# A change to a kernel

A Trainium2 kernel in raw Bass. Each change is traced through the code before it is run; then its result is given, and at the end why.

## The inputs

From the reference program:

~~~python
kernel_name = 'mk_conv_attn_hybrid_d4_conv_nchw512_r4_017889'
~~~

The reference program's inputs, by name, type and shape:

~~~text
x: float32 [8, 128, 16, 16]
L0_conv_Wq: float32 [16, 128]
L0_conv_bq: float32 [16]
L0_conv_Wk: float32 [16, 128]
L0_conv_bk: float32 [16]
L0_conv_Wv: float32 [128, 128]
L0_conv_bv: float32 [128]
L0_conv_gamma: float32 [1]
L0_conv_Wf: float32 [128, 128]
L0_conv_bn_w: float32 [128]
L0_conv_bn_b: float32 [128]
L0_conv_bn_mean: float32 [128]
L0_conv_bn_var: float32 [128]
L1_conv_Wq: float32 [64, 128]
L1_conv_bq: float32 [64]
L1_conv_Wk: float32 [64, 128]
L1_conv_bk: float32 [64]
L1_conv_Wv: float32 [128, 128]
L1_conv_bv: float32 [128]
L1_conv_Ws: float32 [16, 128]
L1_conv_bs: float32 [16]
L1_conv_We: float32 [16, 128]
L1_conv_be: float32 [16]
L2_attn_Wq: float32 [128, 128]
L2_attn_bq: float32 [128]
L2_attn_Wk: float32 [128, 128]
L2_attn_bk: float32 [128]
L2_attn_Wv: float32 [128, 128]
L2_attn_bv: float32 [128]
L2_attn_Wo: float32 [128, 128]
L2_attn_bo: float32 [128]
L2_ffn_gate_w: float32 [128, 8]
L2_ffn_gate_b: float32 [8]
L2_ffn_w1: float32 [8, 128, 512]
L2_ffn_b1: float32 [8, 512]
L2_ffn_w2: float32 [8, 512, 128]
L2_ffn_b2: float32 [8, 128]
L3_attn_Wq: float32 [128, 128]
L3_attn_Wkv: float32 [128, 256]
L3_attn_Wo: float32 [128, 128]
L3_attn_bo: float32 [128]
L3_ffn_router_w: float32 [128, 8]
L3_ffn_w1: float32 [8, 128, 256]
L3_ffn_w2: float32 [8, 256, 128]
L3_ffn_w3: float32 [8, 128, 256]
~~~

## The kernel

This version passes the check below. Parts that the changes do not touch are left out, as marked.

~~~python
from contextlib import ExitStack
import numpy as np
import concourse.bass as bass
from concourse import mybir
F32 = mybir.dt.float32
F32R = mybir.dt.float32r
BF16 = mybir.dt.bfloat16
ALU = mybir.AluOpType
ACT = mybir.ActivationFunctionType
AX = mybir.AxisListType
P = 128
B = 8
N = 256
S = N // P
T = B * N
H, DH = 8, 16
KD = 16
QK1 = 64
E = 8
# ... lines 20 to 22 left out
CH = 512
NCH = T // CH
BLK = B * P
FREE_W = 2
FREE_ACC = 2
FREE_H = 3
FREE_Y = NCH + 1
BN_EPS = 1e-5
LN_EPS = 1e-5
# ... lines 32 to 46 left out
class Chain:
    def __init__(self, engine, sem):
        self.engine, self.sem, self.base, self.n, self.total = engine, sem, None, 0, 0
    def done(self, ins):
        ins.then_inc(self.sem, 1)
        self.n += 1
        return ins
    def wait(self):
        if self.base is None:
            self.engine.wait_ge(self.sem, self.total + self.n)
        else:
            self.engine.wait_ge(self.sem, self.base + self.n)
    def loop(self, i, per):
        self.total += self.n
        self.base, self.n, self.per = i * per + self.total, 0, per
# ... lines 62 to 65 left out
def build(nc, a, out):
    ctx = ExitStack()
    with ctx:
        def sb(name, shape, dt=F32):
            return ctx.enter_context(nc.sbuf_tensor(name, shape, dt))
        def sem(name):
            return ctx.enter_context(nc.semaphore(name))
        ps = ctx.enter_context(nc.psum_tensor("ps", [P, 8, CH], F32))
        def psb(bank):
            return ps[:, bank, :].bitcast(BF16)
        w = sb("w", [P, NPACK])
        def wc(name, lo=0, hi=None, rows=P):
            x, y = AT[name]
            return w[0:rows, x + lo:(y if hi is None else x + hi)]
        ident = wc("ident")
        identb = sb("identb", [P, P], BF16)
        t = sb("t", [P, S, B, P])
        halfs = sb("halfs", [P, B])
        stats = sb("stats", [P, S, B, 6])
        mv = sb("mv", [P, S, B, 2])
        var = sb("var", [P, S, B])
        rstd = sb("rstd", [P, S, B])
        xc = sb("xc", [P, S, B, P])
        lnT = sb("lnT", [P, S, BLK])
        xH = sb("xH", [P, T], F32R)
        xL = sb("xL", [P, T], F32R)
        acc = sb("acc", [P, T])
# ... lines 93 to 95 left out
        wv3H, wv3L = sb("wv3H", [P, P], F32R), sb("wv3L", [P, P], F32R)
# ... lines 97 to 105 left out
        s_rot = sem("rotated_ready")
# ... lines 107 to 132 left out
        chv, chp = Chain(None, dve_s), Chain(None, pool_s)
# ... lines 134 to 251 left out
        def _(act):
# ... lines 253 to 257 left out
            def exponentials(p, i):
                act.wait_ge(m["nm"], i + 1)
                for c in range(4):
                    act.activation(A0[:, p, c, :], bank(p, c // 2)[:, (c % 2) * N:(c % 2 + 1) * N], ACT.Exp,
                                   bias=nm0[:, p, c:c + 1], accum_out=sm0[:, p, c:c + 1]).then_inc(m["ex"], 1)
# ... lines 263 to 282 left out
        def _(dve):
# ... lines 284 to 300 left out
            def normalise(p, i):
                dve.wait_ge(m["ex"], 4 * i + 4)
                chv.done(dve.reciprocal(sm0[:, p, :], sm0[:, p, :]))
                chv.wait()
                dve.tensor_tensor(A0[:, p], A0[:, p], sm0[:, p, :, None].to_broadcast([P, 4, N]), ALU.mult).then_inc(m["an"], 1)
# ... lines 306 to 352 left out
        def ln_moments(dve, ch, halves, images=range(B)):
            for s in halves:
                for b in images:
                    k = dve.bn_stats(stats[:, s, b, :], t[:, s, b, :])
            ch.done(k)
            ch.wait()
            for s in halves:
                for b in images:
                    k = dve.bn_aggr(mv[:, s, b, :], stats[:, s, b, :])
            ch.done(k)
        def ln_variance(dve, ch, s):
            ch.wait()
            dve.tensor_scalar(var[:, s, :], mv[:, s, :, 1], LN_EPS, None, ALU.add).then_inc(ln["var"], 1)
        def ln_pool(pool, n, s):
            pool.wait_ge(ln["var"], S * n + s + 1)
            pool.tensor_tensor(rstd[:, s, :], var[:, s, :], halfs[:], ALU.pow).then_inc(ln["rst"], 1)
        def ln_apply(dve, n, s):
            dve.wait_ge(ln["rst"], S * n + s + 1)
            for b in range(B):
                k = dve.tensor_scalar(xc[:, s, b, :], t[:, s, b, :], mv[:, s, b, 0:1], rstd[:, s, b:b + 1], ALU.subtract, ALU.mult)
            k.then_inc(ln["nrm"], 1)
        def add_bias(pool, n, name, done):
            for s in range(S):
                pool.wait_ge(ln["nrm"], S * n + s + 1)
                ts = t[:, s]
                pool.tensor_tensor(ts, ts, wc(name)[:, None].to_broadcast([P, B, P]), ALU.add).then_inc(done, 1)
        def flat(banks):
            return banks.rearrange("p a b -> p (a b)")
        def ln_transposes(pe, n, done, s):
            pe.wait_ge(ln["nrm"], S * n + s + 1)
            for b in range(B):
                x = pe.transpose(ps[:, 2 * s + b // 4, (b % 4) * P:(b % 4 + 1) * P], xc[:, s, b, :], ident)
            x.then_inc(done, 1)
# ... lines 386 to 392 left out
        POOLS, PES = (1, 3, 4, 6, 7), (0, 2, 5)
# ... lines 394 to 399 left out
        def red_after(s, which, q):
            before = (2 * B - len(PES)) * s + B * which
# ... lines 402 to 463 left out
        def _(dve):
# ... lines 465 to 471 left out
            def rounds2(s, which, product, total):
                for q in range(B):
# ... lines 474 to 484 left out
                    else:
# ... lines 486 to 490 left out
                        chv.wait()
# ... lines 492 to 497 left out
            def centre(s):
# ... lines 499 to 501 left out
                chv.wait()
                dve.tensor_tensor(sc, sc, mx2[:, s][:, :, None].to_broadcast([P, B, B, H]), ALU.subtract).then_inc(m2["ep"], 1)
            def normalise(s):
                dve.wait_ge(m2["e"], s + 1)
                chv.done(dve.tensor_reduce(mx2[:, s], sc2[:, s].rearrange("p q k h -> p q h k"), AX.X, ALU.add))
                chv.wait()
                chv.done(dve.reciprocal(mx2[:, s], mx2[:, s]))
                chv.wait()
                dve.tensor_tensor(sc2[:, s], sc2[:, s], mx2[:, s][:, :, None].to_broadcast([P, B, B, H]), ALU.mult).then_inc(m2["pn"], 1)
                dve.wait_ge(m2["pn"], s + 1)
            def add(s):
                dve.wait_ge(m2["op"], s + 1)
                dve.wait_ge(m2["tbo"], s + 1)
                ts = t[:, s]
                dve.tensor_tensor(ts, ts, ps[:, FB2[s]:FB2[s] + 2, :].rearrange("p a (b c) -> p (a b) c", c=P), ALU.add).then_inc(m2["done"], 1)
# ... lines 517 to 536 left out
            ln_moments(dve, chv, [0])
            ln_variance(dve, chv, 0)
            ln_apply(dve, 1, 0)
# ... lines 540 to 545 stand in the diff
            hc = hid // P
            wcols = (n_up + 1) * hid
            n_bias = hc + 1 if layer == 0 else 0
# ... lines 549 to 558 left out
            bias = own(f"bias_{layer}", [P, 2, hc + 1])
            G = own(f"G_{layer}", [P, 2, T])
            hraw = own(f"hraw_{layer}", [P, 2, hc, CH])
            hH = own(f"hH_{layer}", [P, 2, hc, CH], F32R)
            hL = own(f"hL_{layer}", [P, 2, hc, CH], F32R)
            yg = own(f"yg_{layer}", [P, 2, CH])
            def rounds(engine):
                for k in range(2 * NCH):
                    yield 0, k, False
                with engine.Fori(1, E // 2 - 1) as j:
                    for k in range(2 * NCH):
# ... lines 570 to 579 stand in the diff
                def weights(j, p):
                    sp.wait_ge(z["split"], 2 * j + p + 1)
                    sp.dma_start(wraw[:, p, :], w_in[bass.ds(2 * j + p, 1)].rearrange("e p n -> p (e n)")).then_inc(zw[p][0], 16)
                def gates(j, p):
                    e = 2 * j + p
                    sp.wait_ge(z["yg"], NCH * e + 1)
                    for a_half in range(2):
                        c = slice(a_half * T // 2, (a_half + 1) * T // 2)
                        sp.dma_start(G[:, p, c], gd[layer][bass.ds(e, 1), c].to_broadcast([P, T // 2])).then_inc(zw[p][1 + a_half], 16)
                weights(0, 0)
                weights(0, 1)
                for s in range(S):
                    sp.wait_ge(gs["gT"], S * layer + s + 1)
                    sp.dma_start(gd[layer].rearrange("e (b s n) -> e b s n", b=B, s=S)[:, :, s, :],
                                 gT[:, s, :].rearrange("e (b n) -> e b n", b=B)).then_inc(gs["st"], 16)
                sp.wait_ge(gs["st"], 16 * S * (layer + 1))
                gates(0, 0)
                gates(0, 1)
                with sp.Fori(1, E // 2) as j:
                    for p in range(2):
                        weights(j, p)
# ... lines 601 to 607 stand in the diff
            @blk.gpsimd
            def _(pool):
                pool.sem_inc(z["split"], FREE_W)
                chp.engine = pool
                chp.done(pool.memset(cmp[:], 0.0))
# ... lines 613 to 619 stand in the diff
                lower(0, 0)
                if layer == 0:
                    for i, (name, wh, wl) in enumerate((("Wq3", wq3H, wq3L), ("Wk3", wk3H, wk3L), ("Wv3", wv3H, wv3L))):
                        pool.wait_ge(w3["h"], i + 1)
                        pool.tensor_tensor(wl[:], wc(name), wh[:].bitcast(F32), ALU.subtract).then_inc(w3["l"], 1)
                    pool.wait_ge(w3["h"], 4)
                    pool.tensor_tensor(wtmp[:], wc("Wo3"), wo3[:, 0], ALU.subtract).then_inc(w3["r"], 1)
# ... lines 627 to 642 stand in the diff
                if layer == 0:
                    for name, wh in (("Wq3", wq3H[:]), ("Wk3", wk3H[:]), ("Wv3", wv3H[:]), ("Wo3", wo3[:, 0])):
                        act.activation(wh, wc(name), ACT.Copy).then_inc(w3["h"], 1)
                if layer == 1:
                    for c in range(NCH):
                        act.wait_ge(fin["tp"], c + 1)
                        act.activation(acc[:, c * CH:(c + 1) * CH], ps[:, 4 + c, :], ACT.Copy).then_inc(fin["done"], 1)
                for s in range(S):
                    act.wait_ge(gs["ltp"], S * layer + s + 1)
                    act.activation(lnT[:, s, :], flat(ps[:, 2 * s:2 * s + 2, :]), ACT.Copy).then_inc(gs["lt"], 1)
                act.wait_ge(gs["ep"], layer + 1)
                act.activation(pg[:], lg[:], ACT.Exp).then_inc(gs["e"], 1)
                if layer == 0:
                    act.wait_ge(w3["r"], 1)
                    act.activation(wo3[:, 1], wtmp[:], ACT.Copy).then_inc(w3["h"], 1)
                act.preload_act_table(ACT.Gelu if layer == 0 else ACT.Silu)
# ... lines 659 to 669 stand in the diff
                        act.wait_ge(z["yp"], item - 1 + FREE_Y)
                        for h in range(hc):
                            act.wait_ge(z["hm"], item * hc + h + 1)
                            act.activation(hH[:, k % 2, h, :], hraw[:, k % 2, h, :], ACT.Copy).then_inc(z["hH"], 1)
                    if isinstance(j, int) and item == 0:
# ... lines 675 to 680 stand in the diff
                    for c in range(NCH):
                        for i in range(4):
                            x = pe.transpose(ps[:, 4 + c, i * P:(i + 1) * P], t[:, i % 2, 2 * c + i // 2, :], ident)
                        x.then_inc(fin["tp"], 1)
                LGB = 6
                for s in range(S):
                    ln_transposes(pe, nn, gs["ltp"], s)
                    if layer == 1 and s == 0:
                        pe.wait_ge(fin["done"], NCH)
# ... lines 690 to 696 left out
                def gates_transposed():
                    pe.wait_ge(gs["g"], layer + 1)
                    for s in range(S):
                        for b in range(B):
                            x = pe.transpose(ps[0:E, 4 + 2 * s + b // 4, (b % 4) * P:(b % 4 + 1) * P], lg[:, s * B + b, :], ident)
# ... lines 702 to 712 stand in the diff
                        for u in range(n_up):
                            at = u * hid + h * P
                            o = ps[:, n_up * h + u, :]
                            pe.matmul(o, wH[:, p, at:at + P], xa, start=True, stop=False)
# ... lines 717 to 724 stand in the diff
                    pe.wait_ge(z["hl"], 2 * (item + 1) + FREE_H)
                    for h in range(hc):
                        at = n_up * hid + h * P
                        o = ps[:, 4 + k % 2, :]
                        pe.matmul(o, wH[:, p, at:at + P], hH[:, k % 2, h, :], start=h == 0, stop=False)
                        pe.matmul(o, wH[:, p, at:at + P], hL[:, k % 2, h, :], start=False, stop=False)
# ... lines 731 to 753 stand in the diff
                half = hc // 2
                def upper(j, p):
# ... lines 756 to 766 stand in the diff
                    ln_variance(dve, chv, s)
                for s in halves:
                    ln_apply(dve, nn, s)
                upper(0, 0)
                for s in range(S):
# ... lines 772 to 774 left out
                    chv.wait()
                    dve.tensor_tensor(gate_feature_major(xL, s), lnv, gate_feature_major(xH, s).bitcast(F32), ALU.subtract).then_inc(gs["xl"], 1)
# ... lines 777 to 782 left out
                chv.wait()
                chv.done(dve.tensor_reduce(gmx[:], lg[:], AX.X, ALU.max))
                chv.wait()
                dve.tensor_tensor(lg[:], lg[:], gmx[:, :, None].to_broadcast([P, R, E]), ALU.subtract).then_inc(gs["ep"], 1)
                dve.wait_ge(gs["e"], layer + 1)
                chv.done(dve.tensor_reduce(gmx[:], pg[:], AX.X, ALU.add))
                chv.wait()
                chv.done(dve.reciprocal(gmx[:], gmx[:]))
                chv.wait()
                chv.done(dve.tensor_tensor(pg[:], pg[:], gmx[:, :, None].to_broadcast([P, R, E]), ALU.mult))
                chv.wait()
# ... lines 794 to 801 left out
                chv.wait()
                chv.done(dve.tensor_reduce(lg[:], cmp[:], AX.X, ALU.add))
                chv.wait()
# ... lines 805 to 807 left out
                else:
                    chv.done(k)
                    chv.wait()
                    chv.done(dve.tensor_reduce(gmx[:], lg[:], AX.X, ALU.add))
                    chv.wait()
                    chv.done(dve.reciprocal(gmx[:], gmx[:]))
                    chv.wait()
                    dve.tensor_tensor(lg[:], lg[:], gmx[:, :, None].to_broadcast([P, R, E]), ALU.mult).then_inc(gs["g"], 1)
# ... lines 816 to 827 stand in the diff
                    dve.wait_ge(z["acc"], item - 1 + FREE_ACC)
                    gsl = G[:, p, c * CH:(c + 1) * CH]
                    if layer == 0:
                        dve.scalar_tensor_tensor(yg[:, k % 2, :], ps[:, 4 + k % 2, :], bias[:, p, hc:hc + 1],
# ... lines 832 to 842 stand in the diff
                        for h in range(hc):
# ... lines 844 to 875 stand in the diff
        k3H, k3S = own("k3H", [P, 2, N], F32R), own("k3S", [P, 2, N], F32R)
        v3f = own("v3f", [P, B, S, P])
        v3r = own("v3r", [P, 2, S, P])
        vp3 = own("vp3", [P, B, S, H, 3, DH], BF16)
        mx3 = own("mx3", [P, H // 2, 2 * S])
        sm3 = own("sm3", [P, H // 2, 2 * S])
        smb3 = own("smb3", [P, H // 2, 2 * S], BF16)
        s3 = own("s3", [P, 2, 2 * S, N], BF16)
        p3 = own("p3", [P, 2, 2 * S, N], BF16)
        pT3 = own("pT3", [P, 2, 2, S, N], BF16)
# ... lines 886 to 892 stand in the diff
            for g in range(4):
                step(0, g, True)
            with engine.Fori(1, B - 2) as b:
# ... lines 896 to 908 left out
        def ahead(b, g, n):
            return (b, g + n) if g + n < 4 else (b + 1, g + n - 4)
        def by_head(x):
# ... lines 912 to 919 stand in the diff
                if b % 4 == 0:
                    pool.wait_ge(m3["vf"], b // 4 + 1)
                v, r = by_head(v3f[:, b]), by_head(v3r[:, b % 2])
                pool.tensor_copy(vp3[:, b, :, :, 0, :], v).then_inc(m3["v0"], 1)
                pool.wait_ge(m3["v0"], 2 * b + 1)
                pool.tensor_tensor(r, v, vp3[:, b, :, :, 0, :], ALU.subtract).then_inc(m3["vr"], 1)
                pool.wait_ge(m3["vr"], b + 1)
# ... lines 927 to 951 stand in the diff
                act.activation(dst[:, g, :], ps[:, bank, part * N:(part + 1) * N], ACT.Copy, scale=scale).then_inc(m3["pru"], 1)
            def rounded(b, g):
                i = 4 * b + g
                act.wait_ge(m3["sp"], i + 1)
                if not (isinstance(b, int) and i < 2):
                    act.wait_ge(m3["ex"], 4 * (i - 1))
                act.activation(s3[:, g % 2], ps[:, SB + 2 * (g % 2):SB + 2 * (g % 2) + 2, :].rearrange("p a (s n) -> p (a s) n", s=2), ACT.Copy).then_inc(m3["sb"], 1)
            def exponentials(b, g):
                i = 4 * b + g
                act.wait_ge(m3["sub"], 4 * i + 4)
                if not (isinstance(b, int) and i < 2):
                    act.wait_ge(m3["tp"], i - 1)
                for r in range(4):
                    act.activation(p3[:, g % 2, r, :], s3[:, g % 2, r, :], ACT.Exp, accum_out=sm3[:, g, r:r + 1]).then_inc(m3["ex"], 1)
            def evacuate(b, g):
                i = 4 * b + g
                act.wait_ge(m3["tp"], i + 1)
                if not (isinstance(b, int) and i < 2):
                    act.wait_ge(m3["op"], i - 1)
                act.activation(pT3[:, g % 2].rearrange("p h k n -> p (h k n)"), psb(TB), ACT.Copy).then_inc(m3["pt"], 1)
# ... lines 972 to 979 stand in the diff
            exponentials(0, 0)
# ... lines 981 to 987 stand in the diff
                if there(*ahead(b, g, 1)):
                    exponentials(*ahead(b, g, 1))
            images(act, step)
# ... lines 991 to 1001 stand in the diff
                    pe.wait_ge(m3["prl"], n)
                xa, xb = xH[:, bass.ds(b * N, N)], xL[:, bass.ds(b * N, N)]
                wh, wl = ((wq3H, wq3L), (wk3H, wk3L))[part]
                o, c = ps[:, bank, part * N:(part + 1) * N], slice(g * P, (g + 1) * P)
                pe.matmul(o, wh[:, c], xa, start=True, stop=False)
                pe.matmul(o, wh[:, c], xb, start=False, stop=False)
                pe.matmul(o, wl[:, c], xa, start=False, stop=True).then_inc(m3["prj"], 1)
            def scores(b, g):
                i = 4 * b + g
                if g % 2 == 0:
                    pe.wait_ge(m3["prl"], 4 * b + g + 2)
                if not (isinstance(b, int) and i < 2):
                    pe.wait_ge(m3["sb"], i - 1)
# ... lines 1015 to 1020 left out
                x.then_inc(m3["sp"], 1)
            def transposed(b, g):
                i = 4 * b + g
                pe.wait_ge(m3["p"], 4 * i + 4)
                if not (isinstance(b, int) and i == 0):
                    pe.wait_ge(m3["pt"], i)
                if g in (1, 2) and not (isinstance(b, int) and b == 0):
                    pe.wait_ge(m3["ot" if g == 1 else "done"], b)
                for h in range(2):
                    for kt in range(S):
                        for s in range(S):
                            x = pe.transpose(psb(TB)[:, ((h * S + kt) * S + s) * P:((h * S + kt) * S + s + 1) * P],
                                             p3[:, g % 2, h * S + s, kt * P:(kt + 1) * P], identb[:])
# ... lines 1034 to 1040 stand in the diff
                    pe.wait_ge(m3["o"], b)
                for h in (2 * g, 2 * g + 1):
                    for s in range(S):
# ... lines 1044 to 1048 left out
            def out_transposed(b):
# ... lines 1050 to 1052 left out
                x.then_inc(m3["otp"], 1)
            def final(b):
                pe.wait_ge(m3["ot"], b + 1)
                for s in range(S):
                    for i in range(3):
                        x = pe.matmul(ps[:, TB, s * P:(s + 1) * P], oT3[:, s * P:(s + 1) * P], wo3[:, i, :], start=i == 0, stop=i == 2)
# ... lines 1059 to 1073 stand in the diff
            scores(0, 1)
            project(*fragment(0, 0, 4))
            scores(0, 2)
            project(*fragment(0, 0, 5))
            def step(b, g, first):
                if there(*ahead(b, g, 3)):
                    scores(*ahead(b, g, 3))
                if not (first and g == 0):
                    values(*((b, g - 1) if g else (b - 1, 3)))
                if g == 1 and not first:
                    out_transposed(b - 1)
                if g == 2 and not first:
                    final(b - 1)
                transposed(b, g)
                if there(*fragment(b, g, 6)[:2]):
                    project(*fragment(b, g, 6))
            images(pe, step)
            values(B - 1, 3)
            out_transposed(B - 1)
            final(B - 1)
# ... lines 1094 to 1105 stand in the diff
                if part == 0:
                    x = dve.scalar_tensor_tensor(q3L[:, g, :], src, DH ** -0.5, q3H[:, g, :].bitcast(F32), ALU.mult, ALU.subtract)
                else:
                    x = dve.scalar_tensor_tensor(k3S[:, g, :], k3H[:, g, :].bitcast(F32), wc("kmask"), src, ALU.mult, ALU.add)
                x.then_inc(m3["prl"], 1)
            def centre(b, g):
                dve.wait_ge(m3["sb"], 4 * b + g + 1)
                chv.done(dve.tensor_reduce(mx3[:, g, :], s3[:, g % 2], AX.X, ALU.max))
# ... lines 1114 to 1131 stand in the diff
                    dve.wait_ge(m3["otp"], b)
                with nc.allow_low_precision(reason="the reference's output here is bfloat16; the sum itself is float32"):
                    dve.tensor_reduce(by_head(o3b[:]), ps[:, OB:OB + 2, 0:384].rearrange("p s (h a d) -> p s h d a", h=H, a=3),
                                      AX.X, ALU.add).then_inc(m3["o"], 1)
            def copy_out(b):
                dve.wait_ge(m3["otp"], b + 1)
                if not isinstance(b, int) or b > 0:
                    dve.wait_ge(m3["fp"], b)
                dve.tensor_copy(oT3[:], psb(TB)[:, 0:N]).then_inc(m3["ot"], 1)
            def add(b):
                dve.wait_ge(m3["tbo"], S)
                dve.wait_ge(m3["fp"], b + 1)
                tb = t[:, :, bass.ds(b, 1), :].rearrange("p s b c -> p s (b c)")
# ... lines 1145 to 1158 stand in the diff
                    gather(b - 1)
                if g == 1 and not first:
                    copy_out(b - 1)
                if g == 2 and not first:
                    add(b - 1)
            def count(b):
# ... lines 1165 to 1171 stand in the diff
            add(B - 1)
        experts(1, a["ex3"], 2, F3, "router3", None)
        room.close()
def _layout(inp):
# ... lines 1176 to 1184 left out
        return np.repeat(x.reshape(P, H, 1, DH), 2, axis=2).reshape(P, 2 * H * DH)
# ... lines 1186 to 1208 left out
    def down(x, hid):
        return x.reshape(E, hid // P, P, P).transpose(0, 2, 1, 3).reshape(E, P, hid)
# ... lines 1211 to 1224 left out
~~~

## The check

Each version is built for the chip and then run in the instruction-level simulator with its race detector on. The run must end, and the outputs must be finite and agree with the reference within bounds. A version can fail by a data race, a semaphore race, a deadlock, NaN or inf, wrong values, a read of memory that it has not written, or a refusal by the build. The simulator fills memory that was never written with NaN and refuses most reads of bytes that still belong to an earlier tile. The race detector takes semaphore waits and drains, with what follows from them, as order. Queue order serves between TensorE's matmuls and transposes, except in the row-tile case below; on another engine it does not order a compute instruction's write after an earlier compute instruction's read, whatever the distance. It also counts as data races, when nothing orders them, two engines on one PSUM bank and 32-partition quadrant, reads included; two matmuls from different row tiles of one tiling mode into one bank and quadrant; and two Pool instructions in which different Q7 cores both read or both write the same 16 partitions, the cores being counted from each operand's start partition. A wait on an engine's compute instruction covers its earlier compute instructions. Most reads of SBUF or PSUM bytes last written under another tensor's name are refused, padding included.

## Change 1, to the kernel above

~~~diff
--- before.py
+++ after.py
@@ -540,6 +540,38 @@
             add(1)
         gs = {n: sem("gate_" + n) for n in "ltp lt xl lgp ep e g gp gT st".split()}
         w3 = {n: sem("w3_" + n) for n in "h l r o".split()}
+        c3 = {n: sem("chunk3_" + n) for n in "var rst nrm tp xh xl".split()}
+        def pair(x, c):
+            return x[:, :, 2 * c:2 * c + 2]
+        def pair_variance(dve, ch, c):
+            ch.wait()
+            dve.tensor_scalar(pair(var, c), pair(mv, c)[:, :, :, 1], LN_EPS, None, ALU.add).then_inc(c3["var"], 1)
+        def pair_pool(pool, c):
+            pool.wait_ge(c3["var"], c + 1)
+            pool.tensor_tensor(pair(rstd, c), pair(var, c), halfs[:, 0:4].rearrange("p (s b) -> p s b", s=S), ALU.pow).then_inc(c3["rst"], 1)
+        def pair_apply(dve, c):
+            dve.wait_ge(c3["rst"], c + 1)
+            for s in range(S):
+                for b in (2 * c, 2 * c + 1):
+                    k = dve.tensor_scalar(xc[:, s, b, :], t[:, s, b, :], mv[:, s, b, 0:1], rstd[:, s, b:b + 1], ALU.subtract, ALU.mult)
+            k.then_inc(c3["nrm"], 1)
+        def pair_transposes(pe, c):
+            pe.wait_ge(c3["nrm"], c + 1)
+            for i in range(4):
+                x = pe.transpose(ps[:, 6 + c % 2, i * P:(i + 1) * P], xc[:, i % 2, 2 * c + i // 2, :], ident)
+            x.then_inc(c3["tp"], 1)
+        def pair_high(act, c):
+            act.wait_ge(c3["tp"], c + 1)
+            act.activation(xH[:, c * CH:(c + 1) * CH], ps[:, 6 + c % 2, :], ACT.Copy).then_inc(c3["xh"], 1)
+        def pair_low(dve, c):
+            dve.wait_ge(c3["xh"], c + 1)
+            cols = slice(c * CH, (c + 1) * CH)
+            dve.tensor_tensor(xL[:, cols], ps[:, 6 + c % 2, :], xH[:, cols].bitcast(F32), ALU.subtract).then_inc(c3["xl"], 1)
+        LAST_ORDER = ((0, 0), (0, 1), (1, 0), (1, 1), (0, 2), (0, 3), (1, 2), (1, 3))
+        def place(k, last):
+            return LAST_ORDER[k] if last else (k // NCH, k % NCH)
+        def summed(c):
+            return (E - 2) * NCH + LAST_ORDER.index((1, c)) + 1 + FREE_ACC
         def gate_feature_major(xT, s):
             return xT[:].rearrange("p (b s n) -> p b s n", b=B, s=S)[:, :, s, :]
         def experts(layer, w_in, n_up, hid, gate_w, gate_b):
@@ -570,10 +602,11 @@
                         yield j, k, False
                 for k in range(2 * NCH):
                     yield E // 2 - 1, k, True
+            SUMS = (6, 7, 0, 1)
             z = {n: sem(f"ex{layer}_" + n) for n in "split wH hp act hm hH hl yp yg acc".split()}
             zw = [[sem(f"ex{layer}_{n}{p}") for n in ("w", "ga", "gb")] for p in range(2)]
             fin = {n: sem(f"fin{layer}_" + n) for n in "tp done st".split()}
-            nn = 1 + 2 * layer
+            nn = 1 + layer
             blk = room.enter_context(nc.Block())
             @blk.sync
             def _(sp):
@@ -601,7 +634,7 @@
                         gates(j, p)
                 if layer == 1:
                     for c in range(NCH):
-                        sp.wait_ge(z["acc"], (E - 1) * NCH + c + 1 + FREE_ACC)
+                        sp.wait_ge(z["acc"], summed(c))
                         sp.dma_start(out.rearrange("b c n -> c b n")[:, 2 * c:2 * c + 2, :],
                                      acc[:, c * CH:(c + 1) * CH].rearrange("c (b n) -> c b n", b=2)).then_inc(fin["st"], 16)
                     sp.wait_ge(fin["st"], 16 * NCH)
@@ -613,7 +646,6 @@
                 for s in range(S):
                     if layer == 1 or s == 1:
                         ln_pool(pool, nn, s)
-                pool.sem_inc(z["acc"], FREE_ACC)
                 def lower(j, p):
                     pool.wait_ge(z["wH"], 2 * j + p + 1)
                     pool.tensor_tensor(wL[:, p, 0:wcols], wraw[:, p, 0:wcols], wH[:, p, 0:wcols].bitcast(F32), ALU.subtract).then_inc(z["split"], 1)
@@ -627,16 +659,13 @@
                     pool.wait_ge(w3["r"], 1)
                     pool.wait_ge(w3["h"], 5)
                     pool.tensor_tensor(wo3[:, 2], wtmp[:], wo3[:, 1], ALU.subtract).then_inc(w3["o"], 1)
-                if layer == 1:
-                    pool.wait_ge(fin["done"], NCH)
-                for j, k, last in rounds(pool):
-                    if k == 1:
-                        lower(j, 1)
-                    if k == NCH + 1 and not last:
-                        lower(j + 1, 0)
-                    c = k % NCH
-                    pool.wait_ge(z["yg"], 2 * NCH * j + k + 1 + FREE_Y)
-                    pool.tensor_tensor(acc[:, c * CH:(c + 1) * CH], acc[:, c * CH:(c + 1) * CH], yg[:, k % 2, :], ALU.add).then_inc(z["acc"], 1)
+                with pool.Fori(0, E // 2 - 1) as j:
+                    lower(j, 1)
+                    lower(j + 1, 0)
+                lower(E // 2 - 1, 1)
+                if layer == 0:
+                    pair_pool(pool, 0)
+                    pair_pool(pool, 1)
             @blk.scalar
             def _(act):
                 act.preload_act_table(ACT.Exp)
@@ -659,11 +688,18 @@
                 for j, k, last in rounds(act):
                     item = 2 * NCH * j + k
                     act.wait_ge(z["hl"], 2 * (item - 1) + FREE_H)
+                    def high(g):
+                        if g == 0:
+                            act.wait_ge(z["yp"], item - 1 + FREE_Y)
+                        act.wait_ge(z["act"], item * hc + 2 * g + 2)
+                        act.activation(hH[:, k % 2, 2 * g:2 * g + 2, :], hraw[:, k % 2, 2 * g:2 * g + 2, :], ACT.Copy).then_inc(z["hH"], 1)
                     for h in range(hc):
                         act.wait_ge(z["hp"], item * hc + h + 1)
                         if layer == 0:
                             act.activation(hraw[:, k % 2, h, :], ps[:, h, :], ACT.Gelu,
-                                           bias=bias[:, k // NCH, h:h + 1]).then_inc(z["act"], 1)
+                                           bias=bias[:, place(k, last)[0], h:h + 1]).then_inc(z["act"], 1)
+                            if h >= 2:
+                                high(h - 2)
                         else:
                             act.activation(hraw[:, k % 2, h, :], ps[:, 2 * h, :], ACT.Silu).then_inc(z["act"], 1)
                     if layer == 1:
@@ -675,6 +711,9 @@
                         for s in range(S):
                             act.wait_ge(gs["gp"], S * layer + s + 1)
                             act.activation(gT[:, s, :].rearrange("p (a b) -> p a b", a=2), ps[0:E, 4 + 2 * s:6 + 2 * s, :], ACT.Copy).then_inc(gs["gT"], 1)
+                if layer == 0:
+                    pair_high(act, 0)
+                    pair_high(act, 1)
             @blk.tensor
             def _(pe):
                 if layer == 1:
@@ -702,11 +741,12 @@
                         x.then_inc(gs["gp"], 1)
                 pe.wait_ge(gs["xl"], S * (layer + 1))
                 pe.sem_inc(z["yp"], FREE_Y)
-                def up(j, k):
-                    item, p = 2 * NCH * j + k, k // NCH % 2
-                    xa, xb = xH[:, (k % NCH) * CH:(k % NCH + 1) * CH], xL[:, (k % NCH) * CH:(k % NCH + 1) * CH]
-                    if k % NCH == 0:
-                        pe.wait_ge(z["split"], 2 * j + k // NCH + 1 + FREE_W)
+                def up(j, k, last):
+                    j, k = (j, k) if k < 2 * NCH else (j + 1, 0)
+                    item, (p, c) = 2 * NCH * j + k, place(k, last)
+                    xa, xb = xH[:, c * CH:(c + 1) * CH], xL[:, c * CH:(c + 1) * CH]
+                    if c == 0:
+                        pe.wait_ge(z["split"], 2 * j + p + 1 + FREE_W)
                     for h in range(hc):
                         if not (isinstance(item, int) and item == 0):
                             pe.wait_ge(z["act"] if layer == 0 else z["hm"], (item - 1) * hc + h + 1)
@@ -717,8 +757,8 @@
                             pe.matmul(o, wH[:, p, at:at + P], xb, start=False, stop=False)
                             x = pe.matmul(o, wL[:, p, at:at + P], xa, start=False, stop=True)
                         x.then_inc(z["hp"], 1)
-                def down(j, k):
-                    item, p = 2 * NCH * j + k, k // NCH
+                def down(j, k, last):
+                    item, p = 2 * NCH * j + k, place(k, last)[0]
                     if isinstance(j, int) and item == 0:
                         pe.wait_ge(gs["gT"], S * (layer + 1))
                     pe.wait_ge(z["yg"], item - 1 + FREE_Y)
@@ -731,23 +771,26 @@
                         x = pe.matmul(o, wL[:, p, at:at + P], hH[:, k % 2, h, :], start=False, stop=h == hc - 1)
                     x.then_inc(z["yp"], 1)
                 def sums_transposed(c):
-                    pe.wait_ge(z["acc"], (E - 1) * NCH + c + 1 + FREE_ACC)
+                    pe.wait_ge(z["acc"], summed(c))
                     if c >= 2:
-                        pe.wait_ge(fin["done"], c - 1)
+                        pe.wait_ge(z["act"], E * NCH * hc)
                     for i in range(4):
-                        x = pe.transpose(ps[:, 6 + c % 2, i * P:(i + 1) * P], acc[:, c * CH + i * P:c * CH + (i + 1) * P], ident)
+                        x = pe.transpose(ps[:, SUMS[c], i * P:(i + 1) * P], acc[:, c * CH + i * P:c * CH + (i + 1) * P], ident)
                     x.then_inc(fin["tp"], 1)
-                up(0, 0)
+                up(0, 0, False)
                 gates_transposed()
                 for j, k, last in rounds(pe):
                     if not (last and k == 2 * NCH - 1):
-                        up(j, k + 1)
-                    down(j, k)
-                    if layer == 0 and last and k >= NCH + 2:
-                        sums_transposed(k - NCH - 2)
+                        up(j, k + 1, last)
+                    down(j, k, last)
+                    if layer == 0 and last and k in (NCH, NCH + 1):
+                        sums_transposed(k - NCH)
+                    if layer == 0 and last and k == NCH + 2:
+                        pair_transposes(pe, 0)
                 if layer == 0:
-                    sums_transposed(NCH - 2)
-                    sums_transposed(NCH - 1)
+                    pair_transposes(pe, 1)
+                    sums_transposed(2)
+                    sums_transposed(3)
             @blk.vector
             def _(dve):
                 chv.engine = dve
@@ -756,11 +799,13 @@
                     dve.wait_ge(zw[p][0], 16 * (j + 1))
                     if not isinstance(j, int) or j > 0:
                         dve.wait_ge(z["yp"], NCH * (2 * j + p - 1) + FREE_Y)
+                        dve.wait_ge(z["yg"], NCH * (2 * j + p - 1) + FREE_Y)
                     if layer == 0:
                         dve.tensor_copy(bias[:, p, :], wraw[:, p, wcols:])
                     dve.tensor_copy(wH[:, p, 0:wcols], wraw[:, p, 0:wcols]).then_inc(z["wH"], 1)
                 dve.sem_inc(z["hl"], FREE_H)
                 dve.sem_inc(z["yg"], FREE_Y)
+                dve.sem_inc(z["acc"], FREE_ACC)
                 halves = (0, 1) if layer == 1 else (1,)
                 for s in halves:
                     ln_moments(dve, chv, [s])
@@ -816,12 +861,12 @@
                 def add_sums(c):
                     dve.wait_ge(fin["tp"], c + 1)
                     tc = t[:, :, 2 * c:2 * c + 2, :].rearrange("p s b c -> p b s c")
-                    dve.tensor_tensor(tc, tc, ps[:, 6 + c % 2, :].rearrange("p (b s c) -> p b s c", b=2, s=2), ALU.add).then_inc(fin["done"], 1)
+                    dve.tensor_tensor(tc, tc, ps[:, SUMS[c], :].rearrange("p (b s c) -> p b s c", b=2, s=2), ALU.add).then_inc(fin["done"], 1)
                 def moments_of_sums(c):
                     dve.wait_ge(fin["done"], c + 1)
                     ln_moments(dve, chv, range(S), (2 * c, 2 * c + 1))
-                def gated(j, k):
-                    item, p, c = 2 * NCH * j + k, k // NCH, k % NCH
+                def gated(j, k, last):
+                    item, (p, c) = 2 * NCH * j + k, place(k, last)
                     dve.wait_ge(z["yp"], item + 1 + FREE_Y)
                     if c % 2 == 0:
                         dve.wait_ge(zw[p][1 + c // 2], 16 * (j + 1))
@@ -832,11 +877,17 @@
                                                  gsl, ALU.add, ALU.mult).then_inc(z["yg"], 1)
                     else:
                         dve.tensor_tensor(yg[:, k % 2, :], ps[:, 4 + k % 2, :], gsl, ALU.mult).then_inc(z["yg"], 1)
-                def gated_before(j, k):
+                def added(j, k, last):
+                    item, c = 2 * NCH * j + k, place(k, last)[1]
+                    ac = acc[:, c * CH:(c + 1) * CH]
+                    dve.wait_ge(z["yg"], item + 1 + FREE_Y)
+                    dve.tensor_tensor(ac, ac, yg[:, k % 2, :], ALU.add).then_inc(z["acc"], 1)
+                def before(step, j, k, last):
                     if k > 0:
-                        gated(j, k - 1)
+                        step(j, k - 1, last)
                     elif not (isinstance(j, int) and j == 0):
-                        gated(j - 1, 2 * NCH - 1)
+                        step(j - 1, 2 * NCH - 1, False)
+                dve.wait_ge(s_rot if layer == 0 else fin["done"], 1 if layer == 0 else NCH)
                 for j, k, last in rounds(dve):
                     item = 2 * NCH * j + k
                     if layer == 1:
@@ -844,32 +895,33 @@
                             dve.wait_ge(z["act"], item * hc + h + 1)
                             dve.tensor_tensor(hraw[:, k % 2, h, :], hraw[:, k % 2, h, :], ps[:, 2 * h + 1, :], ALU.mult).then_inc(z["hm"], 1)
                     if layer == 1:
-                        gated_before(j, k)
+                        before(gated, j, k, last)
                     for g in range(2):
                         src, hi = hraw[:, k % 2, g * half:(g + 1) * half, :], hH[:, k % 2, g * half:(g + 1) * half, :]
-                        if layer == 0:
-                            dve.wait_ge(z["act"], item * hc + (g + 1) * half)
-                            if g == 0:
-                                dve.wait_ge(z["yp"], item - 1 + FREE_Y)
-                            dve.tensor_copy(hi, src).then_inc(z["hH"], 1)
                         dve.wait_ge(z["hH"], 2 * item + g + 1)
                         dve.tensor_tensor(hL[:, k % 2, g * half:(g + 1) * half, :], src, hi.bitcast(F32), ALU.subtract).then_inc(z["hl"], 1)
                     if layer == 0:
-                        gated_before(j, k)
-                    if k == 1:
+                        before(gated, j, k, last)
+                    if last and k == 0:
+                        upper(j, 1)
+                    before(added, j, k, last)
+                    if k == 1 and not last:
                         upper(j, 1)
                     if k == NCH + 1 and not last:
                         upper(j + 1, 0)
-                    if layer == 0 and last and k == 2 * NCH - 1:
-                        add_sums(0)
-                        moments_of_sums(0)
-                gated(E // 2 - 1, 2 * NCH - 1)
+                    if layer == 0 and last and k in (NCH + 1, NCH + 2):
+                        add_sums(k - NCH - 1)
+                        moments_of_sums(k - NCH - 1)
+                        pair_variance(dve, chv, k - NCH - 1)
+                    if layer == 0 and last and k in (NCH + 2, NCH + 3):
+                        pair_apply(dve, k - NCH - 2)
+                gated(E // 2 - 1, 2 * NCH - 1, True)
+                added(E // 2 - 1, 2 * NCH - 1, True)
                 if layer == 0:
-                    for c in range(1, NCH):
-                        add_sums(c)
-                        moments_of_sums(c)
-                    for s in range(S):
-                        ln_variance(dve, chv, s)
+                    pair_low(dve, 0)
+                    add_sums(2)
+                    pair_low(dve, 1)
+                    add_sums(3)
         experts(0, a["ex2"], 1, F2, "gate2", "gateb2")
         room.close()
         q3H, q3L = own("q3H", [P, 2, N], F32R), own("q3L", [P, 2, N], F32R)
@@ -886,7 +938,7 @@
         o3b = own("o3b", [P, S, P], BF16)
         oT3 = own("oT3", [P, N], BF16)
         m3 = {n: sem("at3_" + n) for n in
-              "ltp xh xl vp vf v0 vr v prj pru prl sp sb sub ex sbr rc p tp pt op o otp ot fp done tbo".split()}
+              "vp vf v0 vr v prj pru prl sp sb sub ex p tp pt op o otp ot fp done tbo".split()}
         block4 = room.enter_context(nc.Block())
         QKB, TB, SB, OB = 0, 1, 2, 6
         def images(engine, step, around=None):
@@ -912,8 +964,8 @@
             return x.rearrange("p s (h d) -> p s h d", h=H)
         @block4.gpsimd
         def _(pool):
-            for s in range(S):
-                ln_pool(pool, 2, s)
+            pair_pool(pool, 2)
+            pair_pool(pool, 3)
             def split_values(b):
                 if b >= 2:
                     pool.wait_ge(m3["v"], b - 1)
@@ -927,25 +979,16 @@
                 pool.tensor_copy(vp3[:, b, :, :, 1, :], r).then_inc(m3["v0"], 1)
                 pool.wait_ge(m3["v0"], 2 * b + 2)
                 pool.tensor_tensor(vp3[:, b, :, :, 2, :], r, vp3[:, b, :, :, 1, :], ALU.subtract).then_inc(m3["v"], 1)
-            def normalise(i):
-                g = i % 4
-                pool.wait_ge(m3["rc"], i + 1)
-                for r in range(4):
-                    pool.tensor_scalar(p3[:, g % 2, r, :], p3[:, g % 2, r, :], sm3[:, g, r:r + 1], None, ALU.mult).then_inc(m3["p"], 1)
             split_values(0)
-            for i in range(4 * B):
-                normalise(i)
-                if i == 0:
-                    add_bias(pool, 2, "bo3", m3["tbo"])
-                if i % 4 == 1 and i // 4 + 1 < B:
-                    split_values(i // 4 + 1)
+            pool.wait_ge(c3["nrm"], NCH)
+            for s in range(S):
+                ts = t[:, s]
+                pool.tensor_tensor(ts, ts, wc("bo3")[:, None].to_broadcast([P, B, P]), ALU.add).then_inc(m3["tbo"], 1)
+            for b in range(1, B):
+                split_values(b)
         @block4.scalar
         def _(act):
             act.preload_act_table(ACT.Exp)
-            for s in range(S):
-                act.wait_ge(m3["ltp"], s + 1)
-                act.activation(gate_feature_major(xH, s), flat(ps[:, 2 * s:2 * s + 2, :]).rearrange("p (b n) -> p b n", b=B),
-                               ACT.Copy).then_inc(m3["xh"], 1)
             def upper(b, g, part, bank=QKB):
                 act.wait_ge(m3["prj"], 4 * b + 2 * g + part + 1)
                 dst, scale = ((q3H, DH ** -0.5), (k3H, 1.0))[part]
@@ -972,8 +1015,11 @@
             for n in range(4):
                 upper(*fragment(0, 0, n), bank=n)
             for q in range(2):
-                act.wait_ge(m3["vp"], 4 * q + 4)
-                act.activation(v3f[:, 4 * q:4 * q + 4].rearrange("p b s c -> p b (s c)"), ps[:, 4:8, 0:N], ACT.Copy).then_inc(m3["vf"], 1)
+                act.wait_ge(m3["vp"], 2 * q + 2)
+                act.activation(v3f[:, 4 * q:4 * q + 4].rearrange("p b s c -> p (b s c)"), flat(ps[:, 4:6, :]), ACT.Copy).then_inc(m3["vf"], 1)
+                if q == 0:
+                    pair_high(act, 2)
+                    pair_high(act, 3)
             rounded(0, 0)
             rounded(0, 1)
             upper(*fragment(0, 0, 4))
@@ -981,7 +1027,7 @@
             def step(b, g, first):
                 if there(*ahead(b, g, 2)):
                     rounded(*ahead(b, g, 2))
-                if g % 2 == 0 and not (first and g == 0):
+                if not (first and g == 0):
                     evacuate(*((b, g - 1) if g else (b - 1, 3)))
                 if there(*fragment(b, g, 5)[:2]):
                     upper(*fragment(b, g, 5))
@@ -991,11 +1037,9 @@
             evacuate(B - 1, 3)
         @block4.tensor
         def _(pe):
-            for s in range(S):
-                ln_transposes(pe, 2, m3["ltp"], s)
             pe.wait_ge(w3["l"], 3)
             pe.wait_ge(w3["o"], 1)
-            pe.wait_ge(m3["xl"], S)
+            pe.wait_ge(c3["xl"], 2)
             def project(b, g, part, bank=QKB):
                 n = 4 * b + 2 * g + part
                 if not (isinstance(b, int) and n < 4):
@@ -1034,7 +1078,7 @@
                 x.then_inc(m3["tp"], 1)
             def values(b, g):
                 i = 4 * b + g
-                if g == 0 and (not isinstance(b, int) or b + 1 <= B):
+                if g == 0:
                     pe.wait_ge(m3["v"], b + 1)
                 pe.wait_ge(m3["pt"], i + 1)
                 if g == 0 and not (isinstance(b, int) and b == 0):
@@ -1059,15 +1103,22 @@
                 x.then_inc(m3["fp"], 1)
             for n in range(4):
                 project(*fragment(0, 0, n), bank=n)
-            for b in range(B):
-                if b == 4:
+            def project_values(c):
+                if c >= 2:
+                    pe.wait_ge(c3["xl"], c + 1)
                     pe.wait_ge(m3["vf"], 1)
-                for s in range(S):
-                    o, c = ps[:, 4 + b % 4, s * P:(s + 1) * P], slice(b * N + s * P, b * N + (s + 1) * P)
-                    pe.matmul(o, xH[:, c], wv3H[:], start=True, stop=False)
-                    pe.matmul(o, xL[:, c], wv3H[:], start=False, stop=False)
-                    x = pe.matmul(o, xH[:, c], wv3L[:], start=False, stop=True)
+                for i in range(4):
+                    o, cols = ps[:, 4 + c % 2, i * P:(i + 1) * P], slice(c * CH + i * P, c * CH + (i + 1) * P)
+                    pe.matmul(o, xH[:, cols], wv3H[:], start=True, stop=False)
+                    pe.matmul(o, xL[:, cols], wv3H[:], start=False, stop=False)
+                    x = pe.matmul(o, xH[:, cols], wv3L[:], start=False, stop=True)
                 x.then_inc(m3["vp"], 1)
+            project_values(0)
+            project_values(1)
+            pair_transposes(pe, 2)
+            pair_transposes(pe, 3)
+            project_values(2)
+            project_values(3)
             pe.wait_ge(m3["prl"], 4)
             scores(0, 0)
             pe.wait_ge(m3["vf"], 2)
@@ -1094,12 +1145,9 @@
         @block4.vector
         def _(dve):
             chv.engine = dve
-            for s in range(S):
-                ln_apply(dve, 2, s)
-            for s in range(S):
-                dve.wait_ge(m3["xh"], s + 1)
-                dve.tensor_tensor(gate_feature_major(xL, s), flat(ps[:, 2 * s:2 * s + 2, :]).rearrange("p (b n) -> p b n", b=B),
-                                  gate_feature_major(xH, s).bitcast(F32), ALU.subtract).then_inc(m3["xl"], 1)
+            for c in (2, 3):
+                ln_moments(dve, chv, range(S), (2 * c, 2 * c + 1))
+                pair_variance(dve, chv, c)
             def lower(b, g, part, bank=QKB):
                 dve.wait_ge(m3["pru"], 4 * b + 2 * g + part + 1)
                 src = ps[:, bank, part * N:(part + 1) * N]
@@ -1114,18 +1162,14 @@
                 chv.wait()
                 for r in range(4):
                     dve.tensor_scalar(s3[:, g % 2, r, :], s3[:, g % 2, r, :], mx3[:, g, r:r + 1], None, ALU.subtract).then_inc(m3["sub"], 1)
-            def inverse(b, g):
-                i = 4 * b + g
-                dve.wait_ge(m3["ex"], 4 * i + 4)
-                dve.tensor_copy(smb3[:, g, :], sm3[:, g, :]).then_inc(m3["sbr"], 1)
-                dve.wait_ge(m3["sbr"], i + 1)
-                dve.reciprocal(sm3[:, g, :], smb3[:, g, :]).then_inc(m3["rc"], 1)
-            def evacuate(b, g):
-                i = 4 * b + g
-                dve.wait_ge(m3["tp"], i + 1)
-                if not (isinstance(b, int) and i < 2):
-                    dve.wait_ge(m3["op"], i - 1)
-                dve.tensor_copy(pT3[:, g % 2].rearrange("p h k n -> p (h k n)"), psb(TB)).then_inc(m3["pt"], 1)
+            def normalise(b, g):
+                dve.wait_ge(m3["ex"], 4 * (4 * b + g) + 4)
+                chv.done(dve.tensor_copy(smb3[:, g, :], sm3[:, g, :]))
+                chv.wait()
+                chv.done(dve.reciprocal(sm3[:, g, :], smb3[:, g, :]))
+                chv.wait()
+                for r in range(4):
+                    dve.tensor_scalar(p3[:, g % 2, r, :], p3[:, g % 2, r, :], sm3[:, g, r:r + 1], None, ALU.mult).then_inc(m3["p"], 1)
             def gather(b):
                 dve.wait_ge(m3["op"], 4 * b + 4)
                 if not isinstance(b, int) or b > 0:
@@ -1145,14 +1189,16 @@
                 dve.tensor_tensor(tb, tb, ps[:, TB, 0:N].rearrange("p (s c) -> p s c", s=S), ALU.add).then_inc(m3["done"], 1)
             for n in range(4):
                 lower(*fragment(0, 0, n), bank=n)
+            for c in (2, 3):
+                pair_apply(dve, c)
+            for c in (2, 3):
+                pair_low(dve, c)
             centre(0, 0)
             lower(*fragment(0, 0, 4))
             def step(b, g, first):
                 if there(*ahead(b, g, 1)):
                     centre(*ahead(b, g, 1))
-                inverse(b, g)
-                if g % 2:
-                    evacuate(b, g - 1)
+                normalise(b, g)
                 if there(*fragment(b, g, 5)[:2]):
                     lower(*fragment(b, g, 5))
                 if g == 0 and not first:
@@ -1165,7 +1211,7 @@
                 if b is None:
                     chv.end(B - 3)
                 else:
-                    chv.loop(b - 1, 4)
+                    chv.loop(b - 1, 12)
             images(dve, step, count)
             gather(B - 1)
             copy_out(B - 1)
~~~

### Trace

1. Inventory, in diff order.
 - Helpers: `c3` semaphores; `pair_*` touch `var`, `mv`, `rstd`, `xc`, `xH`, `xL`, banks 6 and 7. `LAST_ORDER`, `place`, `summed` reorder the last two experts.
 - Experts: `SUMS = (6, 7, 0, 1)`; `nn = 1 + layer`; the output DMA waits `summed(c)`; the `acc` addition and `sem_inc(z["acc"])` move from Pool to VectorE; layer 0's `hH` copy moves to ScalarE; `upper` gains a `yg` wait.
 - Layer 0's tail normalises chunks 0 and 1 early.
 - Block 4: chunks 2 and 3 there, values two banks at a time, softmax division on VectorE, every `evacuate` on ScalarE, `chv.loop(b - 1, 12)`.

2. Helper shapes. `pair(rstd, c)` and `pair(var, c)` are [P,2,2]; `halfs[:, 0:4]` rearranges to [P,2,2]. `pair(mv, c)[:, :, :, 1]` is also [P,2,2]. Pool touches SBUF only. Transpose column `i*P` holds half `i%2` of image `2c+i//2`, which is column `b*N + s*P` of `xH`. `add_sums` reads the same (b s c) order. The shapes hold.

3. Does `place` agree on all engines? The last round gives k=0..7: chunks 0,1,0,1,2,3,2,3 for experts 6,6,7,7,6,6,7,7. `up(j, 8, False)` becomes `(j+1, 0)`, and place 0 is (0,0) either way. `summed(0)` = 24+2+1+2 = 29, the addition of k=2, the last on chunk 0. `summed(3)` = 24+7+1+2 = 34, all 32 additions.

4. Expert 7's weights are now needed at k=2. `up` waits `split` 2*3+1+1+2 = 10, that is all eight `lower` calls. Pool's loop gives (0,1),(1,0),(1,1),(2,0),(2,1),(3,0), then (3,1), after `lower(0, 0)`. `upper(3, 1)` runs at VectorE k=0 with `yp` 24+5, so matmuls of items 0 to 23 are over, and `yg` 29, which `gated(2,7)` just above it supplies. `weights(3, 1)` needs `split` 8, six calls through (2,1). No cycle. `bias[1]` precedes the `wH` increment, and the chain wH, split, hp reaches ScalarE.

5. Does `added` order its own read of `acc`? In the last round a chunk returns after two items. `gated(k=2)` waits `acc` at item-1+2, so the addition of k=0 is complete before `added(k=2)`. `yg` is waited in `added`, and its slot reuse is covered by that `acc` wait. The initial `acc` for layer 0 stands behind `s_rot`, whose increment is in left-out lines; for layer 1 `fin["done"]` reaches 4 from ScalarE.

6. Is a block boundary ordered? In layer 1 TensorE transposes `t` in its first printed instructions, and VectorE's `ln_moments` reads it, directly after block 4's `add(B - 1)`; this passes, so the boundary orders same-engine accesses too. That covers block 4's `ln_moments` on images 4 to 7 after `add_sums(2)` and `(3)`, which nothing waits on inside the layer.

7. ScalarE `high(g)`. Counts: `high(0)` after h=2, `high(1)` after h=3, two `hH` increments per item, as the wait `2 * item + g + 1` needs. The slices match `half` if hc is 4; F2 is left out, but banks 0 to 3 for `up` fit that. Reads of `hraw` wait `act` at item*4+2g+2. `hH` reuse waits `yp` item-1+5, so `down(item-2)` is over; TensorE issued that before `up(item)`. VectorE's dropped `act` wait follows from `hH`. The next Gelu into the slot waits `hl`, itself behind `hH`.

8. Layer 0's tail, by hand. TensorE k=4: `sums_transposed(0)`, bank 6, waits an addition VectorE does at iteration 3. Iteration 5: `add_sums(0)`, moments, variance; Pool powers pair 0. Iteration 6: `add_sums(1)` (needs TensorE k=5), then `pair_apply(0)`. TensorE k=6 issues `up(7)` and `down(6)` before `pair_transposes(0)`; `nrm` 1 covers the earlier VectorE read of bank 6. Iteration 7 needs `up(7)`, already issued. `pair_transposes(1)` waits `nrm` 2, after `add_sums(1)` read bank 7. `sums_transposed(2)` writes bank 0 only after `act` 128 = 32*4, every Gelu read. All of it advances.

9. May ScalarE overwrite `xH` columns 0 to 1023 there? Last reads of chunks 0 and 1 are `up` k=2 and k=3; `tp` comes from later TensorE work. `xL` follows through `xh`. `pair_low` reads the bank after ScalarE's read by waiting `xh`, so no collision of the kind the Trainium skill's PSUM page describes.

10. `mv`, `stats`, `rstd`, `var` reuse: old readers finished behind `ln["rst"]`, `nrm` and many `chv` waits. `moments_of_sums` waits `fin["done"]`, so `t` is landed before `pair_apply`. With normalisation 2 gone from `ln`, layer 1's n=2 continues the counts 2*2+s+1.

11. Block 4 opening. TensorE: projections in banks 0 to 3, values 0 and 1 in banks 4 and 5, pair transposes in 6 and 7, then values 2 and 3 behind `xl` 3, 4 and `vf` 1. ScalarE copies [P,1024] from `flat(ps[:, 4:6, :])` to four images, in (b s c) order; then `pair_high(2)`, `(3)`, then `vp` 4. VectorE's four `lower` calls depend only on projections; then apply, low. Pool has both powers first. `scores(0, 1)` follows the `vf` 2 wait. Output banks 6, 7 are free after `xl` 4. No circle.

12. Pool adds the bias to `t` after `nrm` 4, past all reads of `t`; `add` waits `tbo` 2. Its later `split_values` wait only `v`, `v0`, `vr`, `vf`.

13. VectorE `normalise`: `ex` covers `sm3` and `p3`; two `chv` waits order copy, reciprocal, product. Increments: one per `centre`, two per `normalise`, times four = 12, equal to `per`. ScalarE rewriting `sm3[:, g]` for the next image waits `tp` i-1, behind `p`, behind the old products.

14. Could all-ScalarE `evacuate` stall? At step i it first does `rounded(i+2)`, needing `scores(i+2)` from TensorE step i-1, then `evacuate(i-1)`, needing `transposed(i-1)`, also step i-1, needing `normalise(i-1)`. TensorE step i's `values(i-1)` and `transposed(i)` need only that. VectorE's `copy_out` and `add` read bank 1 after `values` waited `pt`, so ScalarE's read is past; g=1, 2 transposes wait `ot`, `done`. It closes.

15. Weighing. No printed line yields a fault. The riskiest new access is the early overwrite of `xH` during the expert layer, closed by `act.wait_ge(c3["tp"], c + 1)`. Residual doubt rests on unseen lines: the `s_rot` increment, `Chain.end`, and F2. The forecast is a pass.

Verdict before the run: it passes the check (chance of passing: 83 in 100).

### Result

The version passed the check. It also gave the right result on a Trainium2 chip.

## Why change 1 passed

A near version failed with a data race:

~~~text
RaceCondition: Single-core race (core 0)
WRITE(bias_0) without proper synchronization with prior op READ(bias_0) which is DVE instruction #363, but this WRITE is only synchronized with DVE instructions through #359.
[cut]
~~~

From that version to this one:

~~~diff
--- before.py
+++ after.py
@@ -800,4 +800,5 @@
                     if not isinstance(j, int) or j > 0:
                         dve.wait_ge(z["yp"], NCH * (2 * j + p - 1) + FREE_Y)
+                        dve.wait_ge(z["yg"], NCH * (2 * j + p - 1) + FREE_Y)
                     if layer == 0:
                         dve.tensor_copy(bias[:, p, :], wraw[:, p, wcols:])
~~~

The place most easily broken is the early `upper(j, 1)` at `if last and k == 0:`. In layer 0 it writes `bias[:, 1, :]` directly after `before(gated, j, k, last)`, whose `gated(2, 7)` reads `bias[:, p, hc:hc + 1]` with p = 1, on the same engine. `before(added, ...)`, which waits for that `yg`, comes only afterwards.

The rule, from the check's statement: outside TensorE, queue order does not order a compute instruction's write after an earlier compute instruction's read. The line `dve.wait_ge(z["yg"], NCH * (2 * j + p - 1) + FREE_Y)` supplies the order: 4 * 6 + 5 = 29 means 24 gated items, the read included. The `yp` wait beside it does not: `down` of item 23 waits `yg` 27, which reaches only `gated` of item 21.

The near version lacks exactly this line, and its message names a `bias_0` write after DVE read #363, synchronised only through #359. Likely #363 is `gated(2, 7)` and #359 the `gated` one item earlier, which its `added` waited for.

In the earlier kernel `upper(j, 1)` stood at k = 1, behind VectorE's own `hH` increments and waits, which covered the read. This change moves `hH` to ScalarE.

The chip result covers this version; no chip result is shown for the near version.

The trace in hindsight. The forecast was right. Step 4 decided the matter: it put `upper(3, 1)` at VectorE k=0 with "`yg` 29, which `gated(2,7)` just above it supplies". It used that wait to exclude a stall, though, and never stated that it orders the `bias` write after `gated`'s read; step 15 ranked the `xH` overwrite as riskiest instead. So the reasons reach the deciding line but not its purpose.

Step 14 overstates one point: `values(i-1)` and `transposed(i)` do not need "only that", since `transposed(b, g)` also has `pe.wait_ge(m3["p"], 4 * i + 4)`, which `normalise(i)` supplies, and `values` also waits `v` and `o` at g = 0. Of another engine, `normalise(i)` itself waits only for `exponentials(i)`, which ScalarE issues one step earlier, and the step's conclusion stands.

Step 5 rested on the left-out `s_rot` increment, step 7 on a left-out F2, and step 6 inferred the block boundary's order from the passing kernel. The pass shows no fault in the simulator from these or from the unseen `Chain.end`; it does not state their lines.

To carry over. When a change moves a buffer refill ahead of another step, or moves a self-waited instruction to another engine, list the earlier same-engine reads of every buffer refilled, small ones such as a bias included, and find the wait that now covers each.
